# A change to a kernel

A Trainium2 kernel in raw Bass. Each change is traced through the code before it is run; then its result is given, and at the end why.

## The inputs

From the reference program:

~~~python
kernel_name = 'mk_conv_seq_d4_conv_nchw16_ccc2d2'
~~~

The reference program's inputs, by name, type and shape:

~~~text
x: float32 [32, 16, 256, 256]
L0_conv_W: float32 [16, 16, 3, 3]
L0_conv_b: float32 [16]
L1_conv_w1: float32 [16, 16, 3, 3]
L1_conv_b1: float32 [16]
L1_conv_w2: float32 [16, 16, 3, 3]
L1_conv_b2: float32 [16]
L2_conv_w1: float32 [16, 16, 3, 3]
L2_conv_b1: float32 [16]
L2_conv_w2: float32 [16, 16, 3, 3]
L2_conv_b2: float32 [16]
L3_conv_W1: float32 [1, 32]
L3_conv_b1: float32 [32]
L3_conv_W2: float32 [32, 16]
L3_conv_b2: float32 [16]
L3_conv_c: float32 []
L3_conv_L_multiplier: float32 []
L3_conv_init_L: float32 []
~~~

## The kernel

This version passes the check below.

~~~python
from contextlib import ExitStack
import numpy as np
import concourse.bass as bass
from concourse import mybir
ALU = mybir.AluOpType
ACT = mybir.ActivationFunctionType
F32 = mybir.dt.float32
F32R = mybir.dt.float32r
BF16 = mybir.dt.bfloat16
U16 = mybir.dt.uint16
I32 = mybir.dt.int32
P = 128
IMAGES, CH, SIDE = 32, 16, 256
BR, BC = 4, 2
HB, WB = SIDE // BR, SIDE // BC
PITCH = WB + 2
ROWS = HB + 2
UR = 6
UN = UR * PITCH
SLOT = UN + 2
UPI = ROWS // UR
BODY = 2 * UPI
TRIPS = IMAGES // 2
UNITS = IMAGES * UPI
SHIFT = [1, 1, -1, 1, -1]
LAG = [0, 2, 3, 5, 6]
AHEAD = 2
LOADED = AHEAD + 1
STEPS = UNITS + LAG[4]
NCONV = 5
PS0, PSW = 4, 170
LN_EPS = 1e-6
RING8 = list(range(7)) * 2 + list(range(8))
EROWS = 2 * UR + 1
ACT_ORDER = ["P0", "F3", "P1", "S3hef", "P2", "S2e", "F1", "S2f", "S1hef", "F0", "S0ef"]
DVE_ORDER = ["R", "P0", "S3l", "F2", "S2hl", "P1", "P2", "S1l", "S0hl"]
POOL_ORDER = ["M3", "M2", "H3", "L3", "M1", "H2", "L2", "M0", "Q", "H1", "L1", "H0", "L0"]
PAIRS = [[0, 1, 2, 3, 0], [1, 2, 3, 1, 2]]
def active(l, s):
    return s - LAG[l] < UNITS
def bank_uses(step):
    return [(l, PAIRS[step % 2][4 - l]) for l in (4, 3, 2, 1, 0)]
def previous_use(k, l, tail):
    uses = [(j, m, p) for j in (k - 2, k - 1, k) for m, p in bank_uses(j)
            if not (tail and not active(m, UNITS + j))]
    at = [i for i, (j, m, _) in enumerate(uses) if (j, m) == (k, l)][0]
    for j, m, p in reversed(uses[:at]):
        if p == uses[at][2]:
            return m, k - j
    raise AssertionError
def build_program(nc, x, w0, ws, biases, consts, mlp, scalars, out):
    with ExitStack() as ctx:
        def sb(name, shape, dt):
            return ctx.enter_context(nc.sbuf_tensor(name, shape, dt))
        def sem(name):
            return ctx.enter_context(nc.semaphore(name))
        psum = ctx.enter_context(nc.psum_tensor("psum", [P, 4, 1024], F32))
        x_in = sb("x_in", [P, UN], F32)
        q = sb("q", [P, 2, UN], BF16)
        eq = sb("eq", [P, EROWS * PITCH], BF16)
        t02 = sb("t02", [P, max(RING8) + 1, UN], F32)
        t = [t02, sb("t1", [P, 1, UN], F32), t02, sb("t3", [P, 1, UN], F32)]
        hi = [sb(f"hi{l}", [P, 2, SLOT], F32R) for l in range(4)]
        lo = [sb(f"lo{l}", [P, 2, SLOT], F32R) for l in range(4)]
        ehi = [sb(f"ehi{l}", [P, EROWS * PITCH], F32R) for l in range(4)]
        elo = [sb(f"elo{l}", [P, EROWS * PITCH], F32R) for l in range(4)]
        o = sb("o", [P, UR * WB], F32)
        bias3 = sb("bias3", [P, HB, WB], F32)
        wq = sb("wq", [P, 3, P], BF16)
        wh = [None] + [sb(f"wh{l}", [P, 3, P], F32R) for l in range(1, NCONV)]
        wl = [None] + [sb(f"wl{l}", [P, 3, P], F32R) for l in range(1, NCONV)]
        b = sb("b", [P, NCONV], F32)
        cst = sb("cst", [P, consts.shape[1]], F32)
        zeros = sb("zeros", [P, PITCH], F32)
        scratch = sb("scratch", [P, 4, 1], F32)
        spare = sb("spare", [P, 9], F32)
        mag = sb("mag", [P, UN], F32)
        big = sb("big", [P, UN], F32)
        sgn = sb("sgn", [P, UN], BF16)
        exps = sb("exps", [P, UN], U16)
        half = sb("half", [P, UN], U16)
        rnd = sb("rnd", [P, UN], BF16)
        ml = sb("ml", [P, 3], F32)
        wm = sb("wm", [P, 2, P], F32)
        scl = sb("scl", [P, 3], F32)
        norm = sb("norm", [P, 4, HB], F32)
        absc = sb("absc", [P, 2], F32)
        ramp = big[:, 0:4 * WB].bitcast(I32)
        rel = [mag[:, 0:4 * WB], t[1][:, 0, 0:4 * WB]]
        hid = [o[:, 0:4 * WB], t[3][:, 0, 0:4 * WB]]
        consts_landed = sem("consts_landed")
        x_landed = sem("x_landed")
        mag_ready = sem("mag_ready")
        sgn_ready = sem("sgn_ready")
        clipped = sem("clipped")
        exps_ready = sem("exps_ready")
        half_ready = sem("half_ready")
        dist_ready = sem("dist_ready")
        prec_ready = sem("prec_ready")
        big_ready = sem("big_ready")
        tot_ready = sem("tot_ready")
        rnd_ready = sem("rnd_ready")
        q_ready = sem("q_ready")
        conv_done = [sem(f"conv_done{l}") for l in range(NCONV)]
        read_out = [sem(f"read_out{l}") for l in range(NCONV)]
        weights_split = sem("weights_split")
        hi_ready = [sem(f"hi_ready{l}") for l in range(4)]
        lo_ready = [sem(f"lo_ready{l}") for l in range(4)]
        ehi_ready = [sem(f"ehi_ready{l}") for l in range(4)]
        elo_landed = [sem(f"elo_landed{l}") for l in range(4)]
        ehi_twice = [sem(f"ehi_twice{l}") for l in range(4)]
        elo_twice = [sem(f"elo_twice{l}") for l in range(4)]
        eq_twice = sem("eq_twice")
        eq_landed = sem("eq_landed")
        masked = [sem(f"masked{l}") for l in range(4)]
        edge_done = [sem(f"edge_done{l}") for l in range(4)]
        out_ready = sem("out_ready")
        out_stored = sem("out_stored")
        norm_step = sem("norm_step")
        ln_step = sem("ln_step")
        ramp_ready = sem("ramp_ready")
        rel_ready = sem("rel_ready")
        log_ready = sem("log_ready")
        dist_norm = sem("dist_norm")
        hid_ready = sem("hid_ready")
        bias_mm = sem("bias_mm")
        bias_ready = sem("bias_ready")
        NCONST = 16 * (5 + NCONV)
        CHUNKS = HB // 4
        def slot(l, unit):
            return RING8[unit % BODY] if l in (0, 2) else 0
        def raw(l, count):
            return bias3[:].rearrange("p r w -> p (r w)")[:, 3 * P * l:3 * P * l + count * P]
        def ps_rows(pair):
            return psum[:, pair, PS0:PS0 + UR * PSW].rearrange("p (r w) -> p r w", w=PSW)
        def t_rows(l, unit, c0, c1):
            return t[l][:, slot(l, unit), 0:UN].rearrange("p (r w) -> p r w", w=PITCH)[:, :, c0:c1]
        o_rows = o[:].rearrange("p (r w) -> p r w", w=WB)
        def cols(l):
            return (1, 1 + WB) if SHIFT[l] == -1 or l == 0 else (0, 1 + WB)
        CREDIT = 2
        def masks(l, k):
            if l in (1, 3):
                return k + 1
            return sum((j - LAG[l]) % UPI in (0, UPI - 1) for j in range(k + 1))
        def edges(l, k):
            return sum((j - LAG[l]) % UPI in (0, UPI - 1) for j in range(k + 1))
        block = ctx.enter_context(nc.Block())
        def drive(engine, step, before=None, tail=True):
            if before:
                before()
            with engine.Fori(0, TRIPS) as trip:
                for k in range(BODY):
                    step(trip, k, False)
            if tail:
                for k in range(LAG[4]):
                    step(TRIPS, k, True)
        def runs(l, k, tail):
            return not tail or active(l, UNITS + k)
        def edge_at(unit, shift):
            return UR * (unit % 2) * PITCH + (0 if shift == 1 else PITCH)
        def edge_copies(src, dst, unit, shift):
            at = edge_at(unit, shift)
            if shift == 1:
                return [(dst[0:64, at:at + UN], src[0:64, 0:UN]), (dst[64:128, at:at + UN - 1], src[0:64, 1:UN])]
            return [(dst[64:128, at:at + UN], src[64:128, 0:UN]), (dst[0:64, at + 1:at + UN], src[64:128, 0:UN - 1])]
        def twice(unit, shift):
            return unit % 2 == (0 if shift == 1 else 1)
        def twices(l, k):
            return sum(twice(j - LAG[l], SHIFT[l + 1]) for j in range(k + 1))
        @block.sync
        def _(sp):
            def load(v0, v):
                if v >= 1:
                    sp.wait_ge(sgn_ready, v0 + v + 1)
                    sp.wait_ge(mag_ready, v0 + v + 1)
                sp.dma_start(x_in[:], x[bass.ds(v0 + v, 1), :, :].rearrange("a p n -> (a p) n")
                             ).then_inc(x_landed, 16)
            def edges_of(src, dst, unit, shift, landed):
                for d, x_ in edge_copies(src, dst, unit, shift):
                    sp.dma_start(d, x_).then_inc(landed, 16)
            load(0, 0)
            sp.dma_start(raw(0, 3), w0).then_inc(consts_landed, 16)
            for dst, src in ((cst, consts), (b, biases), (ml, mlp[:, 0:3]), (scl, scalars)):
                sp.dma_start(dst[:], src).then_inc(consts_landed, 16)
            sp.dma_start(wm[:].rearrange("p a m -> p (a m)"), mlp[:, 3:]).then_inc(consts_landed, 16)
            for l in range(1, NCONV):
                sp.dma_start(raw(l, 3), ws[l - 1]).then_inc(consts_landed, 16)
            for v in range(1, LOADED):
                load(0, v)
            sp.wait_ge(eq_landed, 16 * CREDIT)
            for v in range(AHEAD):
                sp.wait_ge(q_ready, v + 2)
                edges_of(q[:, v % 2, :], eq, v, SHIFT[0], eq_landed)
            def step(trip, k, tail):
                sp.wait_ge(out_ready, trip * BODY + k + 1)
                sp.dma_start(out[bass.ds(trip * BODY + k, 1), :, :].rearrange("a p n -> (a p) n"), o[:]
                             ).then_inc(out_stored, 16)
                if not tail:
                    load(trip * BODY, k + LOADED)
                for l in (3, 2, 1, 0):
                    if l == 1 and not tail:
                        sp.wait_ge(q_ready, trip * BODY + k + AHEAD + 2)
                        edges_of(q[:, (k + AHEAD) % 2, :], eq, k + AHEAD, SHIFT[0], eq_landed)
                    if runs(l, k, tail):
                        unit, s = k - LAG[l], SHIFT[l + 1]
                        done = trip * BODY + k + 1 + CREDIT
                        sp.wait_ge(lo_ready[l], done)
                        edges_of(lo[l][:, unit % 2, :].bitcast(F32), elo[l][:].bitcast(F32), unit, s, elo_landed[l])
            drive(sp, step)
            sp.wait_ge(out_stored, 16 * (STEPS + CREDIT))
        def reads_of(l):
            if l == 0:
                return [(q, False, wq[:, dx, :], dx) for dx in (0, 1)] + [(eq, True, wq[:, 2, :], 0)]
            hi_, lo_, ehi_, elo_ = hi[l - 1], lo[l - 1], ehi[l - 1], elo[l - 1]
            return [(hi_, False, w[l][:, dx, :], dx) for dx in (0, 1) for w in (wh, wl)] + [
                (ehi_, True, wh[l][:, 2, :], 0), (ehi_, True, wl[l][:, 2, :], 0),
                (lo_, False, wh[l][:, 0, :], 0), (lo_, False, wh[l][:, 1, :], 1), (elo_, True, wh[l][:, 2, :], 0)]
        @block.tensor
        def _(pe):
            pe.wait_ge(consts_landed, NCONST)
            for c in range(CHUNKS):
                for h in range(2):
                    pe.wait_ge(hid_ready, 2 * c + h + 1)
                    if h == 0 and c >= 2:
                        pe.wait_ge(bias_ready, c - 1)
                    mm = pe.matmul(psum[:, c % 2, 0:4 * WB], wm[:, h, :], hid[h],
                                   start=(h == 0), stop=(h == 1))
                    mm.then_inc(bias_mm, 1)
            pe.wait_ge(bias_ready, CHUNKS)
            pe.wait_ge(weights_split, 2 * (NCONV - 1))
            def step(trip, k, tail):
                for l in (4, 3, 2, 1, 0):
                    if not runs(l, k, tail):
                        continue
                    pair = PAIRS[k % 2][4 - l]
                    m, ago = previous_use(k, l, tail)
                    pe.wait_ge(read_out[m], trip * BODY + k + 1 - ago + CREDIT)
                    unit = k - LAG[l]
                    s = SHIFT[l]
                    if l == 0:
                        pe.wait_ge(q_ready, trip * BODY + k + 2 + 1)
                    c0 = cols(l)[0]
                    width = WB if l == 0 or s == -1 else PITCH
                    rows = ps_rows(pair)
                    reads = reads_of(l)
                    newest = min(k, LAG[l - 1]) if tail else k
                    this = min(k - 1, LAG[l - 1]) if s == 1 and tail else k - 1 if s == 1 else k
                    order = [(i, bank) for i in range(len(reads)) for bank in range(2)]
                    if s == 1:
                        order.sort(key=lambda ib: reads[ib[0]][1] + (reads[ib[0]][1] and ib[1]))
                    for i, bank in order:
                        src, edge, wt, dx = reads[i]
                        if src is eq:
                            pe.wait_ge(eq_landed, trip * (BODY * 32) + 32 * (k + AHEAD) + 16 * CREDIT)
                            pe.wait_ge(eq_twice, trip * (BODY // 2) + (k + AHEAD + 1) // 2)
                        elif edge:
                            n = newest if s == 1 and bank == 1 else this
                            twice_n = twices(l - 1, (n if s == 1 else n - 1) - 1)
                            if src is ehi[l - 1]:
                                pe.wait_ge(ehi_ready[l - 1], trip * (BODY * 2) + 2 * (n + CREDIT))
                                pe.wait_ge(ehi_twice[l - 1], trip * (BODY // 2) + twice_n + CREDIT)
                            else:
                                pe.wait_ge(elo_landed[l - 1], trip * (BODY * 32) + 16 * (2 * n + CREDIT))
                                pe.wait_ge(elo_twice[l - 1], trip * (BODY // 2) + twice_n + CREDIT)
                        elif l:
                            pe.wait_ge((hi_ready if src is hi[l - 1] else lo_ready)[l - 1], trip * BODY + this + CREDIT)
                        if True:
                            if edge:
                                off = edge_at(unit, s) + (3 * bank + s) * PITCH + c0
                                place = src
                            else:
                                place, off = src[:, unit % 2, :], 3 * bank * PITCH + c0 + s * dx
                            if off + 3 * PITCH <= place.shape[1]:
                                rhs = place[:, off:off + 3 * PITCH].rearrange("p (r w) -> p r w", w=PITCH)[
                                    :, :, 0:width]
                            else:
                                in_row = off % PITCH
                                rhs = place[:, off - in_row:off - in_row + 3 * PITCH].rearrange(
                                    "p (r w) -> p r w", w=PITCH)[:, :, in_row:in_row + width]
                            mm = pe.matmul(rows[:, 3 * bank:3 * bank + 3, 0:width], wt, rhs,
                                           start=(i == 0), stop=(i == len(reads) - 1))
                    mm.then_inc(conv_done[l], 1)
            drive(pe, step)
        def split(engine, copy, l, trip, k, parts):
            unit = k - LAG[l]
            src = t[l][:, slot(l, unit), :]
            low = lo[l][:, unit % 2, 0:UN]
            done = trip * BODY + k + 1 + CREDIT
            for n, part in enumerate(parts):
                if part in "l":
                    engine.wait_ge(hi_ready[l], done)
                elif n == 0:
                    engine.wait_ge(read_out[l], done)
                    engine.wait_ge(masked[l], trip * masks(l, BODY - 1) + masks(l, k) + CREDIT)
                if part == "h":
                    copy(hi[l][:, unit % 2, 0:UN], src).then_inc(hi_ready[l], 1)
                elif part in "ef":
                    d, x_ = edge_copies(src, ehi[l], unit, SHIFT[l + 1])["ef".index(part)]
                    copy(d, x_).then_inc(ehi_ready[l], 1)
                else:
                    engine.tensor_tensor(low, src, hi[l][:, unit % 2, 0:UN].bitcast(F32), ALU.subtract
                                         ).then_inc(lo_ready[l], 1)
        @block.scalar
        def _(act):
            def posit(v0, v, part):
                done = v0 + v + 1
                src, n = x_in[:], UN
                if part == 0:
                    act.wait_ge(x_landed, v0 * 16 + 16 * (v + 1))
                    act.wait_ge(q_ready, done)
                    act.activation(mag[:, 0:n], src, ACT.Abs, scale=2.0).then_inc(mag_ready, 1)
                elif part == 1:
                    act.activation(sgn[:, 0:n], src, ACT.Sign).then_inc(sgn_ready, 1)
                else:
                    act.wait_ge(half_ready, done + 1)
                    act.activation(half[:, 0:n], half[:, 0:n], ACT.Abs, bias=cst[:, C_MID:C_MID + 1]
                                   ).then_inc(dist_ready, 1)
            def before():
                act.wait_ge(consts_landed, NCONST)
                n = 3 * P
                act.activation(sgn[:, 0:n], raw(0, 3), ACT.Sign).then_inc(sgn_ready, 1)
                act.activation(mag[:, 0:n], raw(0, 3), ACT.Abs, scale=2.0).then_inc(mag_ready, 1)
                act.wait_ge(half_ready, 1)
                act.activation(half[:, 0:n], half[:, 0:n], ACT.Abs, bias=cst[:, C_MID:C_MID + 1]
                               ).then_inc(dist_ready, 1)
                for v in range(AHEAD):
                    for part in range(3):
                        posit(0, v, part)
                act.activation(absc[:, 0:1], scl[:, 0:1], ACT.Abs).then_inc(ln_step, 1)
                act.activation(absc[:, 1:2], scl[:, 1:2], ACT.Abs, scale=scl[:, 2:3]).then_inc(ln_step, 1)
                act.wait_ge(norm_step, 1)
                act.wait_ge(ln_step, 2)
                act.activation(norm[:, 1, :], norm[:, 0, :], ACT.Ln, scale=absc[:, 0:1], bias=cst[:, C_ONE:C_ONE + 1]
                               ).then_inc(ln_step, 1)
                for c in range(CHUNKS):
                    for h in range(2):
                        i = 2 * c + h
                        act.wait_ge(rel_ready, i + 1)
                        act.activation(rel[h], rel[h], ACT.Ln, scale=absc[:, 0:1],
                                       bias=cst[:, C_ONE:C_ONE + 1]).then_inc(log_ready, 1)
                        act.wait_ge(dist_norm, i + 1)
                        if i >= 2:
                            act.wait_ge(bias_mm, i - 1)
                        act.activation(hid[h], rel[h], ACT.Relu, scale=ml[:, 0:1], bias=ml[:, 1:2]
                                       ).then_inc(hid_ready, 1)
            def evacuate(l, trip, k):
                unit = k - LAG[l]
                c0, c1 = cols(l)
                act.wait_ge(conv_done[l], trip * BODY + k + 1)
                if l == 0:
                    act.wait_ge(read_out[4], trip * BODY + k + CREDIT)
                src = ps_rows(PAIRS[k % 2][4 - l])[:, :, 0:c1 - c0]
                act.activation(t_rows(l, unit, c0, c1), src, ACT.Identity if l == 0 else ACT.Relu,
                               bias=b[:, l:l + 1], scale=0.25 if l == 0 else 1.0).then_inc(read_out[l], 1)
            def copy(dst, src):
                return act.activation(dst, src, ACT.Copy)
            def step(trip, k, tail):
                for task in ACT_ORDER:
                    kind, n = task[0], int(task[1])
                    if kind == "P":
                        if not tail:
                            posit(trip * BODY, k + AHEAD, n)
                    elif runs(n, k, tail):
                        if kind == "F":
                            evacuate(n, trip, k)
                        else:
                            split(act, copy, n, trip, k, task[2:])
            drive(act, step, before)
        @block.vector
        def _(dve):
            def posit(n, dst, done):
                for part in range(3):
                    posit_part(part, n, dst, done)
            def posit_part(part, n, dst, done, step=None):
                if part == 2:
                    posit_round(n, dst, done, step)
                else:
                    (posit_exponent, posit_precision)[part](n, dst, done)
            def posit_exponent(n, dst, done):
                dve.wait_ge(mag_ready, done + 1)
                dve.tensor_scalar(mag[:, 0:n], mag[:, 0:n], 2.0 ** -11, 2.0 ** 13, ALU.max, ALU.min
                                  ).then_inc(clipped, 1)
                dve.wait_ge(clipped, done + 1)
                high = mag[:].bitcast(U16).rearrange("p (n e) -> p n e", e=2)[:, 0:n, 1]
                dve.tensor_scalar(exps[:, 0:n], high, 0x7F80, None, ALU.bitwise_and).then_inc(exps_ready, 1)
                dve.wait_ge(exps_ready, done + 1)
                dve.tensor_scalar(half[:, 0:n], exps[:, 0:n], 1, 0x3F80, ALU.logical_shift_right,
                                  ALU.bitwise_and).then_inc(half_ready, 1)
            def posit_precision(n, dst, done):
                dve.wait_ge(dist_ready, done + 1)
                dve.tensor_scalar(half[:, 0:n], half[:, 0:n], 145.5 * 128, 150.0 * 128, ALU.add, ALU.min
                                  ).then_inc(prec_ready, 1)
                dve.wait_ge(prec_ready, done + 1)
                dve.scalar_tensor_tensor(big[:, 0:n], half[:, 0:n].bitcast(BF16), 1.0, exps[:, 0:n].bitcast(BF16),
                                         ALU.add, ALU.mult).then_inc(big_ready, 1)
            def posit_round(n, dst, done, step=None):
                dve.wait_ge(big_ready, done + 1)
                dve.tensor_tensor(mag[:, 0:n], mag[:, 0:n], big[:, 0:n], ALU.add).then_inc(tot_ready, 1)
                dve.wait_ge(tot_ready, done + 1)
                dve.tensor_tensor(rnd[:, 0:n], mag[:, 0:n], big[:, 0:n], ALU.subtract).then_inc(rnd_ready, 1)
                dve.wait_ge(rnd_ready, done + 1)
                dve.wait_ge(sgn_ready, done + 1)
                if step is not None:
                    dve.wait_ge(conv_done[0], step + 1)
                dve.tensor_tensor(dst, rnd[:, 0:n], sgn[:, 0:n], ALU.mult).then_inc(q_ready, 1)
            def before():
                dve.wait_ge(consts_landed, NCONST)
                posit(3 * P, wq[:].rearrange("p a m -> p (a m)"), 0)
                for v in range(AHEAD):
                    posit(UN, q[:, v % 2, :], v + 1)
                for l in range(1, NCONV):
                    both = raw(l, 3).rearrange("p (a m) -> p a m", m=P)
                    dve.tensor_copy(wh[l][:], both).then_inc(weights_split, 1)
                    dve.wait_ge(weights_split, 2 * l - 1)
                    dve.tensor_tensor(wl[l][:], both[:, 0:3, :], wh[l][:, 0:3, :].bitcast(F32), ALU.subtract
                                      ).then_inc(weights_split, 1)
                dve.memset(eq[:], 0.0).then_inc(eq_landed, 16 * CREDIT)
                dve.wait_ge(ln_step, 2)
                dve.tensor_scalar(norm[:, 0, :], cst[:, C_ROW:C_ROW + HB], absc[:, 1:2], None, ALU.max
                                  ).then_inc(norm_step, 1)
                dve.wait_ge(ln_step, 3)
                dve.tensor_scalar(norm[:, 2, :], norm[:, 1, :], LN_EPS, None, ALU.add).then_inc(norm_step, 1)
                dve.wait_ge(norm_step, 2)
                dve.reciprocal(norm[:, 3, :], norm[:, 2, :]).then_inc(norm_step, 1)
                dve.wait_ge(norm_step, 3)
                dve.wait_ge(ramp_ready, 1)
                def distance(c):
                    for h in range(2):
                        if c >= 1:
                            dve.wait_ge(hid_ready, 2 * (c - 1) + h + 1)
                        base = cst[:, C_REL + 2 * c + h:C_REL + 2 * c + h + 1]
                        dve.tensor_scalar(rel[h], ramp, base, 0.0, ALU.add, ALU.max
                                          ).then_inc(rel_ready, 1)
                        dve.wait_ge(log_ready, 2 * c + h + 1)
                        for r in range(4):
                            m = dve.tensor_scalar(rel[h][:, r * WB:(r + 1) * WB], rel[h][:, r * WB:(r + 1) * WB],
                                                  norm[:, 3, 4 * c + r:4 * c + r + 1], None, ALU.mult)
                        m.then_inc(dist_norm, 1)
                for c in range(CHUNKS):
                    distance(c)
                    dve.wait_ge(bias_mm, 2 * c + 2)
                    dve.tensor_scalar(bias3[:, 4 * c:4 * c + 4, :], psum[:, c % 2, 0:4 * WB].rearrange(
                        "p (r w) -> p r w", w=WB), ml[:, 2:3], None, ALU.add).then_inc(bias_ready, 1)
                dve.wait_ge(bias_ready, CHUNKS)
                for l in range(4):
                    if l != 2:
                        dve.memset(t[l][:], 0.0).then_inc(read_out[l], CREDIT)
                    dve.memset(hi[l][:].bitcast(F32), 0.0).then_inc(hi_ready[l], CREDIT)
                    dve.memset(lo[l][:].bitcast(F32), 0.0).then_inc(lo_ready[l], CREDIT)
                    dve.memset(ehi[l][:].bitcast(F32), 0.0).then_inc(ehi_ready[l], 2 * CREDIT)
                    dve.memset(elo[l][:].bitcast(F32), 0.0).then_inc(elo_landed[l], 16 * CREDIT)
                    dve.memset(spare[:, l:l + 1], 0.0).then_inc(ehi_twice[l], CREDIT)
                    dve.memset(spare[:, 5 + l:6 + l], 0.0).then_inc(elo_twice[l], CREDIT)
                dve.memset(spare[:, 4:5], 0.0).then_inc(read_out[2], CREDIT)
                dve.memset(zeros[:], 0.0).then_inc(read_out[4], CREDIT)
                dve.memset(o[:], 0.0).then_inc(out_stored, 16 * CREDIT)
                for l in range(NCONV):
                    dve.wait_ge(read_out[l], CREDIT)
                for l in range(4):
                    dve.wait_ge(hi_ready[l], CREDIT)
                    dve.wait_ge(lo_ready[l], CREDIT)
                    dve.wait_ge(ehi_ready[l], 2 * CREDIT)
                dve.wait_ge(weights_split, 2 * (NCONV - 1))
                dve.wait_ge(out_stored, 16 * CREDIT)
                dve.wait_ge(bias_ready, CHUNKS)
            def residual(trip, k):
                unit = k - LAG[2]
                dve.wait_ge(conv_done[2], trip * BODY + k + 1)
                dve.scalar_tensor_tensor(t_rows(2, unit, 1, 1 + WB), ps_rows(PAIRS[k % 2][2])[:, :, 0:WB],
                                         b[:, 2:3], t_rows(0, unit, 1, 1 + WB), ALU.add, ALU.add
                                         ).then_inc(read_out[2], 1)
            def result(trip, k):
                unit = k - LAG[4]
                dve.wait_ge(conv_done[4], trip * BODY + k + 1)
                dve.wait_ge(out_stored, trip * (BODY * 16) + 16 * (k + CREDIT))
                dve.scalar_tensor_tensor(o_rows, ps_rows(PAIRS[k % 2][0])[:, :, 0:WB], b[:, 4:5],
                                         t_rows(2, unit, 1, 1 + WB), ALU.add, ALU.add).then_inc(read_out[4], 1)
                ui = unit % UPI
                r0, r1 = (1 if ui == 0 else 0), (UR - 1 if ui == UPI - 1 else UR)
                g = UR * ui - 1
                dve.wait_ge(read_out[4], trip * BODY + k + 1 + CREDIT)
                dve.tensor_tensor(o_rows[:, r0:r1, :], o_rows[:, r0:r1, :], bias3[:, g + r0:g + r1, :],
                                  ALU.add).then_inc(out_ready, 1)
            def copy(dst, src):
                return dve.tensor_copy(dst, src)
            def step(trip, k, tail):
                where, done = q[:, (k + AHEAD) % 2, :], trip * BODY + k + AHEAD + 1
                for task in DVE_ORDER:
                    kind, n = task[0], int((task + "0")[1])
                    if kind == "R":
                        result(trip, k)
                    elif kind == "P":
                        if not tail:
                            posit_part(n, UN, where, done, trip * BODY + k)
                    elif runs(n, k, tail):
                        if kind == "F":
                            residual(trip, k)
                        else:
                            split(dve, copy, n, trip, k, task[2:])
            drive(dve, step, before)
        @block.gpsimd
        def _(pool):
            def before():
                pool.wait_ge(q_ready, AHEAD + 1)
                pool.iota(ramp, pattern=[[BR, 4], [-BC, WB]], base=0, channel_multiplier=0).then_inc(ramp_ready, 1)
                pool.wait_ge(consts_landed, NCONST)
                pool.wait_ge(read_out[4], CREDIT)
                for l in range(4):
                    pool.wait_ge(read_out[l], CREDIT)
                    pool.tensor_tensor(scratch[:, l, :], zeros[:, 0:1], zeros[:, 0:1], ALU.mult).then_inc(masked[l], CREDIT)
                pool.wait_ge(eq_landed, 16 * (2 * AHEAD + CREDIT))
                for v in range(0, AHEAD, 2):
                    row_twice(eq, v, SHIFT[0]).then_inc(eq_twice, 1)
            def mask(l, trip, k):
                    unit = k - LAG[l]
                    ui = unit % UPI
                    rows = t_rows(l, unit, 0, PITCH)
                    if l in (0, 2):
                        if ui in (0, UPI - 1):
                            r = 0 if ui == 0 else UR - 1
                            pool.wait_ge(read_out[l], trip * BODY + k + 1 + CREDIT)
                            pool.tensor_tensor(rows[:, r, :], zeros[:], zeros[:], ALU.mult).then_inc(masked[l], 1)
                    else:
                        pool.wait_ge(read_out[l], trip * BODY + k + 1 + CREDIT)
                        edge = rows[:, :, 0:WB + 1:WB]
                        mask = cst[:, C_EDGE:C_EDGE + 2 * UR].rearrange("p (r e) -> p r e", e=2)
                        first = pool.tensor_tensor(edge, edge, mask, ALU.mult)
                        if ui == 0:
                            first.then_inc(edge_done[l], 1)
                            pool.wait_ge(edge_done[l], trip * 4 + edges(l, k))
                            pool.tensor_tensor(rows[:, 0, :], rows[:, 0, :], cst[:, C_TOP:C_TOP + PITCH], ALU.mult).then_inc(masked[l], 1)
                        elif ui == UPI - 1:
                            first.then_inc(edge_done[l], 1)
                            pool.wait_ge(edge_done[l], trip * 4 + edges(l, k))
                            pool.tensor_tensor(rows[:, UR - 2, :], rows[:, UR - 2, :], cst[:, C_BOTTOM:C_BOTTOM + PITCH],
                                               ALU.mult).then_inc(masked[l], 1)
                        else:
                            first.then_inc(masked[l], 1)
            def row_twice(src, unit, shift):
                at, to = (0, 2 * UR) if shift == 1 else (2 * UR, 0)
                row = src[:, at * PITCH:(at + 1) * PITCH]
                other = src[:, to * PITCH:(to + 1) * PITCH]
                if src is eq:
                    return pool.tensor_tensor(other, row, zeros[:].bitcast(BF16)[:, 0:PITCH], ALU.add)
                return pool.tensor_tensor(other, row.bitcast(F32), zeros[:], ALU.add)
            def twice_hi(l, trip, k):
                if twice(k - LAG[l], SHIFT[l + 1]):
                    pool.wait_ge(ehi_ready[l], trip * (2 * BODY) + 2 * (k + 1 + CREDIT))
                    row_twice(ehi[l], k - LAG[l], SHIFT[l + 1]).then_inc(ehi_twice[l], 1)
            def twice_lo(l, trip, k):
                if twice(k - LAG[l], SHIFT[l + 1]):
                    pool.wait_ge(elo_landed[l], trip * (32 * BODY) + 16 * (2 * (k + 1) + CREDIT))
                    row_twice(elo[l], k - LAG[l], SHIFT[l + 1]).then_inc(elo_twice[l], 1)
            def twice_q(trip, v):
                if twice(v, SHIFT[0]):
                    pool.wait_ge(eq_landed, trip * (32 * BODY) + 16 * (2 * (v + 1) + CREDIT))
                    row_twice(eq, v, SHIFT[0]).then_inc(eq_twice, 1)
            def step(trip, k, tail):
                for task in POOL_ORDER:
                    kind, l = task[0], int((task + "0")[1])
                    if kind == "Q":
                        if not tail:
                            twice_q(trip, k + AHEAD)
                    elif runs(l, k, tail):
                        {"M": mask, "H": twice_hi, "L": twice_lo}[kind](l, trip, k)
            drive(pool, step, before)
C_MID, C_ONE, C_EDGE = 0, 1, 2
C_ROW = C_EDGE + 2 * UR
C_REL = C_ROW + HB
C_TOP = C_REL + 2 * (HB // 4)
C_BOTTOM = C_TOP + PITCH
C_END = C_BOTTOM + PITCH
def constants():
    c = np.zeros((P, C_END), np.float32)
    c[:, C_MID] = -63.5 * 128
    c[:, C_ONE] = 1.0
    p = np.arange(P)
    r, par = p // 32, p % 32 // 16
    for row in range(UR):
        c[:, C_EDGE + 2 * row] = par == 1
        c[:, C_EDGE + 2 * row + 1] = par == 0
    for g in range(HB):
        c[:, C_ROW + g] = BR * g + r
    c[:, C_TOP:C_TOP + PITCH] = (r == 3)[:, None]
    c[:, C_BOTTOM:C_BOTTOM + PITCH] = (r < 3)[:, None]
    for n in range(HB // 4):
        for h in range(2):
            c[:, C_REL + 2 * n + h] = 16 * n + r - h
    return c
def banded(w, shift):
    m = np.zeros((4, P, P), w.dtype)
    base = 0 if shift == 1 else 2
    for read in range(4):
        dy, dx = shift * (read // 2), shift * (read % 2)
        for r in range(BR):
            for c in range(BC):
                for r2 in range(BR):
                    for c2 in range(BC):
                        ky = BR * dy + r - r2 + base
                        kx = BC * dx + c - c2 + base
                        if 0 <= ky < 3 and 0 <= kx < 3:
                            i, j = (r * BC + c) * CH, (r2 * BC + c2) * CH
                            m[read, i:i + CH, j:j + CH] = w[:, :, ky, kx].T
    return m
def with_edges(m, shift):
    e = np.zeros_like(m[0])
    if shift == 1:
        e[0:64], e[64:128] = m[2][0:64], m[3][0:64]
    else:
        e[64:128], e[0:64] = m[2][64:128], m[3][64:128]
    return np.stack([m[0], m[1], e])
def flat(m):
    return np.ascontiguousarray(m.transpose(1, 0, 2)).reshape(P, -1)
def kernel(**inputs):
    import concourse.bacc as bacc
    from concourse.bass_utils import run_bass_kernel_spmd
    a = {n: np.ascontiguousarray(v) for n, v in inputs.items()}
    f = np.float32
    x = a["x"]
    padded = np.zeros((IMAGES, CH, BR * (ROWS - 1), BC * (PITCH - 1)), x.dtype)
    padded[:, :, 1:1 + SIDE, 1:1 + SIDE] = x
    blocks = padded.reshape(IMAGES, CH, ROWS - 1, BR, PITCH - 1, BC).transpose(3, 5, 1, 0, 2, 4)
    stream = np.zeros((P, IMAGES, ROWS, PITCH), x.dtype)
    stream[:, :, 1:, 1:] = blocks.reshape(P, IMAGES, ROWS - 1, PITCH - 1)
    xs = np.zeros((UNITS + LOADED, P, UN), x.dtype)
    xs[:UNITS] = stream.reshape(P, UNITS, UN).transpose(1, 0, 2)
    names = ["L0_conv_b", "L1_conv_b1", "L1_conv_b2", "L2_conv_b1", "L2_conv_b2"]
    biases = np.stack([np.tile(a[n], BR * BC) for n in names], axis=1)
    weights = ["L0_conv_W", "L1_conv_w1", "L1_conv_w2", "L2_conv_w1", "L2_conv_w2"]
    wb = [banded(a[n], s) for n, s in zip(weights, SHIFT)]
    wb = [flat(with_edges(m, s)) for m, s in zip(wb, SHIFT)]
    hidden = a["L3_conv_W1"].shape[1]
    mlp = np.zeros((P, 3 + 2 * P), x.dtype)
    mlp[:, 0] = np.tile(a["L3_conv_W1"][0], BR)
    mlp[:, 1] = np.tile(a["L3_conv_b1"], BR)
    mlp[:, 2] = np.tile(a["L3_conv_b2"], BR * BC)
    for h in range(2):
        for r in range(BR):
            at = 3 + h * P + (r * BC + h) * CH
            mlp[r * hidden:(r + 1) * hidden, at:at + CH] = a["L3_conv_W2"]
    scalars = np.stack([np.broadcast_to(a[n], (P,)) for n in
                        ("L3_conv_c", "L3_conv_L_multiplier", "L3_conv_init_L")], axis=1)
    arrays = {"in_x": xs, "in_w0": wb[0], "in_b": np.ascontiguousarray(biases), "in_const": constants(),
              "in_mlp": mlp, "in_scalars": np.ascontiguousarray(scalars)}
    for l in range(1, NCONV):
        arrays[f"in_w{l}"] = wb[l]
    nc = bacc.Bacc("TRN2", target_bir_lowering=False, num_devices=1)
    aps = {n: nc.dram_tensor(n, v.shape, mybir.dt.from_np(v.dtype), kind="ExternalInput").ap()
           for n, v in arrays.items()}
    out = nc.dram_tensor("out", (STEPS, P, UR * WB), F32, kind="ExternalOutput").ap()
    build_program(nc, aps["in_x"], aps["in_w0"], [aps[f"in_w{l}"] for l in range(1, NCONV)], aps["in_b"],
                  aps["in_const"], aps["in_mlp"], aps["in_scalars"], out)
    got = run_bass_kernel_spmd(nc, [arrays], core_ids=[0]).results[0]["out"]
    y = got[LAG[4]:].reshape(IMAGES, UPI, P, UR, WB).transpose(0, 2, 1, 3, 4).reshape(IMAGES, P, ROWS, WB)
    y = y[:, :, 1:1 + HB, :].reshape(IMAGES, BR, BC, CH, HB, WB).transpose(0, 3, 4, 1, 5, 2)
    return np.ascontiguousarray(y).reshape(IMAGES, CH, SIDE, SIDE)
~~~

## The check

Each version is built for the chip and then run in the instruction-level simulator with its race detector on. The run must end, and the outputs must be finite and agree with the reference within bounds. A version can fail by a data race, a semaphore race, a deadlock, NaN or inf, wrong values, a read of memory that it has not written, or a refusal by the build. The simulator fills memory that was never written with NaN and refuses most reads of bytes that still belong to an earlier tile.

## Change 1, to the kernel above

~~~diff
--- before.py
+++ after.py
@@ -34,7 +34,7 @@
 EROWS = 2 * UR + 1
 ACT_ORDER = ["P0", "F3", "P1", "S3hef", "P2", "S2e", "F1", "S2f", "S1hef", "F0", "S0ef"]
 DVE_ORDER = ["R", "P0", "S3l", "F2", "S2hl", "P1", "P2", "S1l", "S0hl"]
-POOL_ORDER = ["M3", "M2", "H3", "L3", "M1", "H2", "L2", "M0", "Q", "H1", "L1", "H0", "L0"]
+POOL_ORDER = ["h2", "l2", "M3", "h3", "h1", "l3", "l1", "M2", "h0", "l0", "M1", "Q", "M0"]
 PAIRS = [[0, 1, 2, 3, 0], [1, 2, 3, 1, 2]]
 def active(l, s):
     return s - LAG[l] < UNITS
@@ -256,7 +256,7 @@
                             pe.wait_ge(eq_twice, trip * (BODY // 2) + (k + AHEAD + 1) // 2)
                         elif edge:
                             n = newest if s == 1 and bank == 1 else this
-                            twice_n = twices(l - 1, (n if s == 1 else n - 1) - 1)
+                            twice_n = twices(l - 1, (n if s == 1 else n - 1) - 1) + twice(-1 - LAG[l - 1], s)
                             if src is ehi[l - 1]:
                                 pe.wait_ge(ehi_ready[l - 1], trip * (BODY * 2) + 2 * (n + CREDIT))
                                 pe.wait_ge(ehi_twice[l - 1], trip * (BODY // 2) + twice_n + CREDIT)
@@ -562,8 +562,11 @@
                     if kind == "Q":
                         if not tail:
                             twice_q(trip, k + AHEAD)
-                    elif runs(l, k, tail):
-                        {"M": mask, "H": twice_hi, "L": twice_lo}[kind](l, trip, k)
+                    elif kind == "M":
+                        if runs(l, k, tail):
+                            mask(l, trip, k)
+                    elif runs(l, k - 1, tail):
+                        {"h": twice_hi, "l": twice_lo}[kind](l, trip, k - 1)
             drive(pool, step, before)
 C_MID, C_ONE, C_EDGE = 0, 1, 2
 C_ROW = C_EDGE + 2 * UR
~~~

### Trace

1. Hunks in order.
 - `POOL_ORDER` replaces the `H`/`L` tasks by `h`/`l`, moves `h2`, `l2` to the front, `h3` behind `M3`, and `Q` before `M0`. This touches rows 0 and 12 of `ehi`, `elo`, `eq`.
 - The PE's `twice_n` gains `twice(-1 - LAG[l - 1], s)`, for `ehi_twice` and `elo_twice`.
 - Pool dispatch runs `twice_hi`/`twice_lo` with `k - 1`, gated by `runs(l, k - 1, tail)`. Masks keep `k`.

2. Sizes: UPI = 11, BODY = 22, so 11 doublings per trip. At trip 0, k=0, Pool processes step -1. By layer: l=0 unit -1, shift 1: none. l=1 unit -3, shift -1: one. l=2 unit -4, shift 1: one. l=3 unit -6, shift -1: none. The PE adds `twice(-1,1)`=0, `twice(-3,-1)`=1, `twice(-4,1)`=1, `twice(-6,-1)`=0. The counts match, and since BODY is even, steps -1 to 22t+m hold e + 11t + twices(0..m) doublings.

3. Do the extra doublings read unready bytes? `twice_hi` at k=-1 waits `ehi_ready >= 2*(0+2)` = 4, which the memset supplies; `twice_lo` waits 32, likewise. They copy zeros. Closed by those waits.

4. Can the PE wait too high? Conv2 at k=0 has n=0, `twices(1,-2)`=0, plus 1: 11t+1+CREDIT. It needs only step -2 but waits for step -1, which Pool does in `h1`, `l1` at this k=0. Before them stand `h2 l2 M3 h3`, and `l3` before `l1`. `M3` needs `read_out[3]`, hence conv3, which the PE issues before conv2. Conv3 at k=0 needs `h2`, `l2`, the first two tasks. Conv4 adds nothing, and `11t` has been reached because step -1 is no doubling for l=3. No cycle.

5. A middle step, k=10. Conv3 bank 1 has n=10 and needs doublings through step 9: `h2`, `l2` at step 10, before `M3`. Conv1 needs them through 9: `h0`, `l0` follow `M2`, which needs conv2; conv2 precedes conv1 and needs doublings only through 8. Conv4 needs 8, done by `h3` at step 9. `h1`, `l1`, `h3`, `l3` wait only on step 9 data, whose masks are already issued. No deadlock.

6. `Q` before `M0`: it waits for the eq DMAs of v=k+2, hence `lo_ready[3]`, `lo_ready[2]` and `q_ready`. DVE `P2` needs `conv_done[0]` of step k. Conv0 needs `eq_twice` through v=k+1, from `Q` one step earlier, and no `M0` of step k. DVE's `S0hl` stands after `P2`. Closed.

7. Can Act or a DMA overwrite the source row before the late doubling reads it? For shift -1 the source is row 12, written by odd units (rows 7–12); even units write rows 1–6. The next odd write is two steps on. There the split waits for `read_out[l]` of step j+2, behind conv l+1 of step j+2, which waits for doubling j. `h3` after `M3` is therefore harmless: the write that `M3` releases in that step has the other parity.

8. For shift 1 masks are rare, so `masked` cannot be relied on. The source is row 0, next written at step j+2. For l=2, conv3 of j+1 waits for both doublings of j, then conv2 of j+2 leads to `read_out[2]`, the split and `lo_ready[2]`. For l=0, conv1 of j+1 and conv0 of j+2 do the same. The copied-to row: the doubling waits on `ehi_ready` of step j, behind the PE's earlier readers. The first trip's extra copies are ordered by the added 1 (conv3 step 0, conv2 step 1). Closed.

9. Can step k's DMAs satisfy Pool's `elo_landed` wait for k-1? The Trainium skill's DMA page warns about DMAs in flight on one semaphore. Step k's DMA for layer l needs `lo_ready[l]` of k, behind `read_out[l]`, behind conv l+1 of k or an earlier PE wait for `elo_landed` through k-1 in the same step. The new increments therefore start after the old ones are full.

10. Tail: k=0 processes step -1 for every layer. For l=2, k reaches 3 and conv3's `min(k, 3)` matches. For l=3, k=5 processes step 4, whose unit 351 is odd, with both edge copies issued. Conv4 at k=5 needs doublings through 3, done at k=4.

11. Operands keep their shapes and engines; Pool touches SBUF only. Same-row Pool writes are two steps apart with semaphore waits between.

12. No fault found. The riskiest new access is the late row-0 read in `ehi[2]`/`elo[2]`, closed by the PE's `ehi_twice` and `elo_twice` waits before the `conv_done` that releases the next split. The forecast is a pass.

Verdict before the run: it passes the check (chance of passing: 90 in 100).

### Result

The version passed the check.

## Why change 1 passed

A near version deadlocked:

~~~text
DeadlockException: Deadlock detected!
simulate(): machine quiescent with 12 timeline(s) still parked — deadlock:
  Core 0: PE waits for PL, PL waits for ACT, ACT waits for PE.
  The program has branches, so an instruction said to be still to come may never run.
  Core 0: PE is stuck at I-974 (Matmult, kernel.py:281): ehi_twice2 (Sem142) is 2 and must be >= 3. PL I-8340 (TensorTensor, kernel.py:546) would add 1, but comes 2 instructions after I-8334, where PL is stuck; 12 more instructions would add to it.
[cut]
~~~

From that version to this one:

~~~diff
--- before.py
+++ after.py
@@ -35,5 +35,5 @@
 ACT_ORDER = ["P0", "F3", "P1", "S3hef", "P2", "S2e", "F1", "S2f", "S1hef", "F0", "S0ef"]
 DVE_ORDER = ["R", "P0", "S3l", "F2", "S2hl", "P1", "P2", "S1l", "S0hl"]
-POOL_ORDER = ["M3", "h3", "h2", "h1", "h0", "M2", "l3", "l2", "l1", "l0", "M1", "Q", "M0"]
+POOL_ORDER = ["h2", "l2", "M3", "h3", "h1", "l3", "l1", "M2", "h0", "l0", "M1", "Q", "M0"]
 PAIRS = [[0, 1, 2, 3, 0], [1, 2, 3, 1, 2]]
 def active(l, s):
~~~

The order of `h2` and `M3` first matters in the first step. Conv3 at k=0 has `twice_n` = `twices(2, ...)` = 0 plus `twice(-4, 1)` = 1, so with `CREDIT` = 2 it waits for `ehi_twice[2]` >= 3. The memset supplies only 2. The missing increment comes from `twice_hi(2, trip, -1)`, which is the task `h2` of that same step. `M3` in that step waits for `read_out[3]`, which `evacuate(3, ...)` on the scalar engine gives only after `conv_done[3]`.

Pool takes its tasks in order, so `h2` and `l2` must stand before `M3`. The passing `POOL_ORDER` begins `"h2", "l2", "M3"`.

The near version began `"M3", "h3", "h2"`. Its message matches: PE has `ehi_twice2` at 2 and needs 3, and the Pool instruction that would add 1 comes after the one where Pool is stuck. Pool waits for ACT, and ACT waits for PE. The message does not print Pool's wait; it is likely `M3`'s wait on `read_out[3]`, as `h3` issues nothing at step -1 (unit -6 is even). The rule comes from the code: an in-order queue must not wait for the result of a matmul before it issues the doubling that the matmul needs.

The trace in hindsight. Step 4 decided it, with "Conv3 at k=0 needs `h2`, `l2`, the first two tasks"; step 5 repeats the argument for a middle step. Step 12 ranks the late row-0 read as riskiest, while the near run broke on the place of `h2` against `M3`.

Step 8's "(conv3 step 0, conv2 step 1)" names the steps that need the extra copies. Conv2 already waits at step 0: `twices(1, -2)` = 0, plus 1, plus `CREDIT` = 3, as step 4 itself counts.

The pass settles the deadlock doubts of steps 4 to 6 and the tail of step 10 in the simulator. The row reuse of steps 7 and 8 and the shared `elo_landed` count of step 9 drew no report there; on a chip they are not run.

To carry over. When work on an in-order queue is deferred by a step, check for each deferred task that it stands before any task on that queue whose wait leads back, through other engines, to the consumer of the deferred result, and count the semaphore at the first step.
